# A change to a kernel

A Trainium2 kernel in raw Bass. Each change is traced through the code before it is run; then its result is given, and at the end why.

## The inputs

From the reference program:

~~~python
kernel_name = 'mk_xattn_ffn_d2_seqx_r4_3f2755'
~~~

The reference program's inputs, by name, type and shape:

~~~text
x: float32 [16, 128, 512]
ctx_2048: float32 [16, 128, 512]
L0_xattn_w_in: float32 [384, 128]
L0_xattn_b_in: float32 [384]
L0_xattn_w_out: float32 [128, 128]
L0_xattn_b_out: float32 [128]
L0_xattn_w_ct: float32 [128, 128]
L0_xattn_b_ct: float32 [128]
L0_ffn_weight1: bfloat16 [1408, 512]
L0_ffn_weight2: bfloat16 [1408, 512]
L0_ffn_weight3: bfloat16 [512, 1408]
L1_xattn_wq: float32 [512, 512]
L1_xattn_bq: float32 [512]
L1_xattn_wkv: float32 [1024, 512]
L1_xattn_bkv: float32 [1024]
L1_xattn_wp: float32 [512, 512]
L1_xattn_bp: float32 [512]
L1_ffn_gate_w: float32 [32, 512]
L1_ffn_bias: float32 [32]
L1_ffn_w_gate: float32 [32, 256, 512]
L1_ffn_w_up: float32 [32, 256, 512]
L1_ffn_w_down: float32 [32, 512, 256]
L1_ffn_sg: float32 [256, 512]
L1_ffn_su: float32 [256, 512]
L1_ffn_sd: float32 [512, 256]
~~~

## The kernel

This version passes the check below. Parts that the changes do not touch are left out, as marked.

~~~python
import math
from contextlib import ExitStack
import concourse.bass as bass
from concourse import mybir
ALU = mybir.AluOpType
ACT = mybir.ActivationFunctionType
AX = mybir.AxisListType
F32 = mybir.dt.float32
F16 = mybir.dt.float16
BF16 = mybir.dt.bfloat16
U32 = mybir.dt.uint32
P = 128
NB, S, D = 16, 128, 512
# ... lines 14 to 21 left out
FT = FF // P
KT = D // P
BLK = 64
WCOL = 3 * FF * D // P
# ... lines 26 to 31 left out
NE, TOPK = 32, 6
# ... lines 33 to 49 left out
def phase_layer0_attention(nc, T, I):
    ctx = ExitStack()
    sb = lambda n, s, d: ctx.enter_context(nc.sbuf_tensor(n, s, d))
    T["used"] = []
    dma_sem = lambda n: T["ctx"].enter_context(nc.semaphore(n))
    def sem(n):
        T["used"].append(ctx.enter_context(nc.semaphore(n)))
        return T["used"][-1]
    x, wn = T["x"], T["wn"]
    ident, identb = T["ident"], T["identb"]
# ... lines 60 to 65 left out
    bias = sb("bias0", [P, 5], F32)
    bv_row = sb("bv_row", [P, P], F32)
    mask = sb("band_mask", [P, 2, WIN], BF16)
    stats = sb("stats", [P, NB, 6], F32)
    mv = sb("mv", [P, NB, 2], F32)
    std = sb("std", [P, NB, 1], F32)
    rstd = sb("rstd", [P, NB, 1], F32)
# ... lines 73 to 84 left out
    ot = sb("o_t", [P, D], F32)
# ... lines 86 to 128 left out
    s_ctx = [dma_sem("a_ctx0"), dma_sem("a_ctx1")]
    s_c, s_cx, s_ko, s_sc = sem("a_const"), sem("a_const_pool"), sem("a_k_ones"), sem("a_sc")
    s_st, s_mv, s_std, s_rstd = sem("a_bn"), sem("a_mv"), sem("a_std"), sem("a_rstd")
# ... lines 132 to 138 left out
    s_vp, s_v = sem("a_v_proj"), sem("a_v")
# ... lines 140 to 176 left out
    with nc.Block() as block:
# ... lines 178 to 230 left out
        def _(pool):
# ... lines 232 to 243 left out
            def load_nf(m):
                src = I[("nf_w1", "nf_w2", "nf_w3")[m]]
# ... lines 246 to 402 left out
        def _(pe):
# ... lines 404 to 427 left out
            def scores(u, b, g, c):
# ... lines 429 to 435 left out
                for k in range(2):
                    kt = 2 * kp + k
# ... lines 438 to 441 left out
            def pv(u, b, g, kp):
# ... lines 443 to 445 left out
                for k in range(2):
                    kt = 2 * kp + k
# ... lines 448 to 467 left out
            def ct(i):
# ... lines 469 to 614 left out
        def _(dve):
# ... lines 616 to 622 left out
            def row_scale(k, lo, hi):
                dve.wait_ge(s_std, k + 2)
                dve.reciprocal(rstd[:, lo:hi], std[:, lo:hi]).then_inc(s_rstd, 1)
                dve.wait_ge(s_rstd, k + 1)
                mean = mv[:, lo:hi, 0:1] if k < 2 else negmean[:, lo:hi]
                dve.scalar_tensor_tensor(out=nmr[:, lo:hi], in0=mean, scalar=-1.0 if k < 2 else 1.0, in1=rstd[:, lo:hi],
                                         op0=ALU.mult, op1=ALU.mult).then_inc(s_nmr, 1)
# ... lines 630 to 644 left out
            def gated(i, b):
                dve.wait_ge(s_ro, i + 1)
                dve.wait_ge(s_ctx[b], 8 * (i - b) + 16)
                ge(dve, s_ct, i)
                dve.tensor_tensor(yy[:], ro[:], ctx_sb[:, b, :], ALU.mult).then_inc(s_y, 1)
            def v_copy(i, b):
                dve.wait_ge(s_vp, i + 1)
                ge(dve, s_pv, 4 * i - 4)
                dve.tensor_tensor(va[:, b, :, :, 0:D0], G[0][:].rearrange("p (t h d) -> p t h d", t=QT, d=D0),
                                  bv_row[:].rearrange("p (o h d) -> p o h d", o=1, d=D0).broadcast_to((P, QT, H0, D0)),
                                  ALU.add).then_inc(s_v, 1)
# ... lines 656 to 679 left out
            def o_norm(i, g):
# ... lines 681 to 684 left out
                dve.reciprocal(rs[:].rearrange("p (a o) -> p a o", o=1), o4[:, :, D0:D0 + 1]).then_inc(s_rs, 1)
# ... lines 686 to 749 left out
            dve.tensor_reduce(sc1[:, 0:MNB], blocked(wn[:, 0:MCOL]), AX.X, ALU.max, apply_absolute_value=True).then_inc(s_am, 1)
# ... lines 751 to 844 left out
            def next_stats(lo, hi):
                for b in range(lo, hi):
                    dve.bn_stats(T["stats"][:, b, :], x[:, b, :]).then_inc(s_st, 1)
# ... lines 848 to 855 left out
def layer_norm_stats(dve, x, b, stats, mv, s_st, s_mv):
    dve.bn_stats(stats[:, b, :], x[:, b, :]).then_inc(s_st, 1)
    dve.wait_ge(s_st, b + 1)
    dve.bn_aggr(mv[:, b, :], stats[:, b, :]).then_inc(s_mv, 1)
def attention_weights(nc, ctx):
    sb = lambda n, s, d: ctx.enter_context(nc.sbuf_tensor(n, s, d))
    sem = lambda n: ctx.enter_context(nc.semaphore(n))
    return {
        "nat": sb("c_wnat", [P, 2, KT, D], F32),
        "int": sb("c_wint", [P, 2, KT, D], BF16),
        "absmax": sb("c_wam", [P, 2, KT], F32),
        "scale": sb("c_wscale", [P, 2, KT], F32),
        "recip": sb("c_wrecip", [P, 2, KT], F32),
        "diag": sb("c_diag", [P, KT, P], F32),
        "kv": sb("c_wkv", [P, KT, 2 * D], F32),
# ... lines 871 to 877 stand in the diff
        sp.dma_start(W["nat"][:, m, :, :], I[name].rearrange("(o p) n -> p o n", p=P)).then_inc(W["s_w"], 16)
    sp.dma_start(W["kv"][:], I["wkv_t"].rearrange("(k p) n -> p k n", p=P)).then_inc(W["s_wr"], 16)
    sp.dma_start(W["bqk"][:, 0:KT], I["bq"]).then_inc(W["s_wr"], 16)
# ... lines 881 to 886 stand in the diff
    if part < 2:
        dve.wait_ge(W["s_w"], 32)
        dve.tensor_reduce(W["absmax"][:, part], nat[:, part], AX.X, ALU.max, apply_absolute_value=True).then_inc(s_wi, 1)
    elif part == 2:
        dve.wait_ge(s_wi, 2)
        dve.tensor_scalar(W["scale"][:], W["absmax"][:], 1.0 / 127.0, 1e-8, ALU.mult, ALU.max).then_inc(s_wi, 1)
        dve.wait_ge(s_wi, 3)
        dve.reciprocal(W["recip"][:], W["scale"][:]).then_inc(s_wi, 1)
    elif part < 5:
        m = part - 3
        dve.wait_ge(s_wi, 4)
        for t in range(KT):
            op = dve.tensor_scalar(nat[:, m, t, :], nat[:, m, t, :], W["recip"][:, m, t:t + 1], RND, ALU.mult, ALU.add)
        op.then_inc(s_wi, 1)
    elif part < 7:
        m = part - 5
        dve.wait_ge(s_wi, 5 + m)
        dve.tensor_scalar(W["int"][:, m], nat[:, m], -RND, None, ALU.add).then_inc(W["s_wch"], 1)
    elif part == 7:
        for t in range(KT):
            op = dve.tensor_scalar(W["diag"][:, t, :], ident[:], W["scale"][:, 1, t:t + 1], None, ALU.mult)
        op.then_inc(W["s_wch"], 1)
    else:
        dve.tensor_scalar(W["scale"][:, 0, :], W["scale"][:, 0, :], D1 ** -0.5, None, ALU.mult).then_inc(s_wi, 1)
def phase_layer0_ffn(nc, T, I, W):
    ctx = ExitStack()
    sb = lambda n, s, d: ctx.enter_context(nc.sbuf_tensor(n, s, d))
    sem = lambda n: ctx.enter_context(nc.semaphore(n))
    x, wn, ident, identb, ones = T["x"], T["wn"], T["ident"], T["identb"], T["ones"]
    XS = 2048.0
    GT = 4
# ... lines 918 to 920 left out
    LAST = FT - 1
    w12 = sb("w12_t", [P, 2, KT, FF], BF16)
    w3 = sb("w3_t", [P, FT, D], BF16)
    stats = sb("f_stats", [P, GT, 6], F32)
    mv = sb("f_mv", [P, GT, 2], F32)
    std = sb("f_std", [P, GT, 1], F32)
    rstd = sb("f_rstd", [P, GT, 1], F32)
# ... lines 928 to 933 left out
    hinv = sb("f_h_unscale", [P, 1], F32)
    hs = sb("f_h_scale", [P, 1], F32)
    sa = sb("f_silu", [P, 2, N], F32)
    hf = sb("f_h", [P, 2, N], F32)
    hp = sb("f_hparts", [P, 2, 2, N], F16)
    PS = [ctx.enter_context(nc.psum_tensor(f"f_ps{k}", [P, 512], F32)) for k in range(8)]
    A, B, O = PS[0:2], PS[2:4], PS[4:8]
    XBANK = [A[1], B[1], A[0], B[0]]
    s_i16, s_st, s_mv, s_std, s_rstd = (sem(n) for n in ("f_id", "f_bn", "f_mv", "f_std", "f_rstd"))
    s_wm, s_wmm, s_hs = sem("f_wmax_step"), sem("f_wmax_mm"), sem("f_h_scale_step")
    s_wT, s_wTa, s_wTd = sem("f_w_turn"), sem("f_w_copy_act"), sem("f_w_copy_dve")
# ... lines 945 to 947 left out
    s_o, s_x2, s_st3 = sem("f_out"), sem("f_x2"), sem("f_x2_stats")
# ... lines 949 to 951 left out
    def tile_banks():
        out = []
        for ft in range(0, FT, 2):
            for m in range(2):
                out.append([(m * 5632 + f * D + kt * P, m, f) for f in range(ft, min(ft + 2, FT)) for kt in range(KT)])
        for ft in range(0, FT, 2):
# ... lines 958 to 960 left out
    NW = len(banks)
# ... lines 962 to 973 left out
    def bank16(r, dt):
        return r[:].bitcast(dt)
    def copy_weights(copy, p):
        n = order[p][1]
        m, f0, cnt = banks[n][0][1], banks[n][0][2], len(banks[n])
        src = bank16(PS[place(p)], BF16)[:, 0:cnt * P].rearrange("p (f k c) -> p f k c", k=KT, c=P)
# ... lines 980 to 983 left out
        return copy(dst, src)
    def copy_rows(copy, bank, gi, t):
        return copy(xt[:, :, :, bass.ds(gi * N + t * P, P)], bank16(bank, F16).rearrange("p (q k c) -> p q k c", q=2, k=KT))
    with nc.Block() as block:
# ... lines 988 to 993 stand in the diff
            used = sorted(s.num for s in T["used"])
            assert used == list(range(used[0], used[-1] + 1))
            pool.sem_clear(range(used[0], used[-1] + 1))
        @block.tensor
        def _(pe):
            def turn_rows(bank, gi, t):
                pe.wait_ge(s_lo, GT * gi + t + 1)
                for q in range(2):
                    for kt in range(KT):
                        mm = pe.transpose(bank16(bank, F16)[:, (q * KT + kt) * P:(q * KT + kt + 1) * P],
                                          xp[:, t, q, kt * P:(kt + 1) * P], ident16[:])
                mm.then_inc(s_xT, 1)
            pe.transpose(PS[7][0:2, 0:P], T["wmax"][:], ident[:]).then_inc(s_wmm, 1)
            for p, (what, n, _, _) in enumerate(order):
# ... lines 1008 to 1016 left out
                mm.then_inc(s_wT, 1)
                if p == 6:
                    pe.wait_ge(s_wm, 2)
                    pe.matmul(PS[7][:, 0:2], ones[0:2, :], wmd[:], start=True, stop=True).then_inc(s_wmm, 1)
# ... lines 1021 to 1023 left out
            def hidden(n, g, ft, par):
# ... lines 1025 to 1027 left out
                pe.wait_ge(s_h, n + (FREE if ft == 0 else 1))
# ... lines 1029 to 1035 left out
            def down(n, g, ft, par):
                pe.wait_ge(s_h1, n + 1)
                pe.wait_ge(s_h2, n + FREE + 1)
                for t in range(GT):
                    if ft == 0:
                        pe.wait_ge(s_x2, GT * g + t + 1)
                    for q in range(2):
                        mm = pe.matmul(O[t][:], hp[:, par, q, t * P:(t + 1) * P], w3[:, ft, :],
                                       start=(ft == 0 and q == 0), stop=(ft == LAST and q == 1))
                mm.then_inc(s_o, 1)
            def body(g, last):
                for ft in range(FT):
                    n = g * FT + ft
                    hidden(n, g, ft, ft % 2)
                    if ft >= 1:
                        down(n - 1, g, ft - 1, (ft - 1) % 2)
                n = g * FT + LAST
                if not last:
                    pe.wait_ge(s_h, n + FREE)
                    turn_rows(XBANK[0], g + 1, 0)
                    turn_rows(XBANK[1], g + 1, 1)
                    pe.wait_ge(s_h, n + FREE + 1)
# ... lines 1058 to 1064 stand in the diff
            def root(gi):
                act.wait_ge(s_mv, GT * gi + GT)
                ge(act, s_rstd, 2 * gi)
                act.activation(std[:], mv[:, :, 1:2], ACT.Sqrt, bias=T["eps"][:, 0:1]).then_inc(s_std, 1)
            turned = 0
            for p, (what, n, _, _) in enumerate(order):
# ... lines 1071 to 1074 left out
                if what == "wa":
                    act.wait_ge(s_wT, turned)
                    copy_weights(copy, p).then_inc(s_wTa, 1)
                elif what == "x" and n % 2 == 0:
                    act.wait_ge(s_xT, n + 1)
                    copy_rows(copy, PS[place(p)], 0, n).then_inc(s_xTa, 1)
            def tile(n, ft, par):
                act.wait_ge(s_ab, 2 * n + 1)
                act.wait_ge(s_h, n + (FREE if ft == 0 else 1))
                act.activation(sa[:, par, :], A[par][:], ACT.Silu, scale=1.0 / XS).then_inc(s_si, 1)
                act.wait_ge(s_h, n + FREE + 1)
                act.wait_ge(s_o, n + (FREE if ft == 0 else 1))
                act.activation(hp[:, par, 0, :], hf[:, par, :], ACT.Copy).then_inc(s_h1, 1)
            def body(g, last):
                for ft in range(FT):
# ... lines 1090 to 1100 stand in the diff
                dve.memset(hf[:, 0, k:k + 1], 0.0).then_inc(s, FREE)
            dve.memset(hf[:, 1, 0:1], 0.0).then_inc(s_x2, GT)
            dve.memset(hf[:, 1, 1:2], 0.0).then_inc(s_st, GT)
            def rows(gi, t):
                return x[:, bass.ds(GT * gi + t, 1), :].rearrange("p o d -> p (o d)")
            def row_stats(gi, t):
                ge(dve, s_n, GT * gi)
                dve.bn_stats(stats[:, t, :], rows(gi, t)).then_inc(s_st, 1)
                dve.wait_ge(s_st, GT * gi + t + 1)
                dve.nop(nofuse=True)
                dve.bn_aggr(mv[:, t, :], stats[:, t, :]).then_inc(s_mv, 1)
            def invert(gi):
                dve.wait_ge(s_std, gi + 1)
                dve.reciprocal(rstd[:], std[:]).then_inc(s_rstd, 1)
                dve.wait_ge(s_rstd, 2 * gi + 1)
                dve.tensor_scalar(rstd[:], rstd[:], XS, None, ALU.mult).then_inc(s_rstd, 1)
                dve.wait_ge(s_rstd, 2 * gi + 2)
            def split_rows(gi, t):
# ... lines 1119 to 1122 left out
                dve.tensor_scalar(xn[:, t % 2, :], rows(gi, t), mv[:, t, 0:1], rstd[:, t, :], ALU.subtract, ALU.mult).then_inc(s_n, 1)
# ... lines 1124 to 1127 left out
            for t in range(GT):
                dve.bn_aggr(mv[:, t, :], T["stats"][:, t, :]).then_inc(s_mv, 1)
            dve.wait_ge(s_wmm, 1)
            dve.tensor_reduce(wm[:], PS[7][0:2, 0:P], AX.X, ALU.max).then_inc(s_wm, 1)
# ... lines 1132 to 1137 left out
            dve.tensor_copy(hs[:], PS[7][:, 0:1]).then_inc(s_wm, 1)
            dve.wait_ge(s_wm, 3)
            dve.tensor_tensor(hinv[:], hs[:], PS[7][:, 1:2], ALU.mult).then_inc(s_hs, 1)
# ... lines 1141 to 1143 left out
            dve.reciprocal(hs[:], hinv[:]).then_inc(s_hs, 1)
# ... lines 1145 to 1148 left out
            for p, (what, n, _, _) in enumerate(order):
                if what != "x":
                    turned += 1
                if what == "wd":
                    dve.wait_ge(s_wT, turned)
                    copy_weights(dve.tensor_copy, p).then_inc(s_wTd, 1)
                elif what == "x" and n % 2 == 1:
                    dve.wait_ge(s_xT, n + 1)
                    copy_rows(dve.tensor_copy, PS[place(p)], 0, n).then_inc(s_xTd, 1)
            def tile(n, ft, par):
                dve.wait_ge(s_ab, 2 * n + 2)
                dve.wait_ge(s_si, n + 1)
                dve.wait_ge(s_h2, n + (FREE if ft == 0 else 1))
                dve.scalar_tensor_tensor(out=hf[:, par, :], in0=B[par][:], scalar=hs[:, 0:1], in1=sa[:, par, :],
                                         op0=ALU.mult, op1=ALU.mult).then_inc(s_h, 1)
                dve.wait_ge(s_h1, n + 1)
                dve.tensor_tensor(hp[:, par, 1, :], hf[:, par, :], hp[:, par, 0, :], ALU.subtract).then_inc(s_h2, 1)
            def body(g, last):
# ... lines 1167 to 1172 stand in the diff
                        if ft < GT:
                            row_stats(g + 1, ft)
                        elif ft == GT + 1:
                            invert(g + 1)
                        elif ft > GT + 1 and ft < 2 * GT + 2:
                            split_rows(g + 1, ft - GT - 2)
# ... lines 1179 to 1181 left out
                        copy_rows(dve.tensor_copy, XBANK[t], g + 1, t).then_inc(s_xTd, 1)
                dve.wait_ge(s_o, FT * g + FT + FREE)
# ... lines 1184 to 1190 stand in the diff
    ctx.close()
def phase_layer1_attention(nc, T, I, W):
    ctx = ExitStack()
    sb = lambda n, s, d: ctx.enter_context(nc.sbuf_tensor(n, s, d))
    sem = lambda n: ctx.enter_context(nc.semaphore(n))
    x, ident, identb, ones = T["x"], T["ident"], T["identb"], T["ones"]
    H, DH, SCALE = H1, D1, D1 ** -0.5
    GB = 2
    GN = GB * P
# ... lines 1200 to 1212 stand in the diff
    xq = sb("c_xq", [P, 2, D], BF16)
    sxd = sb("c_sx_diag", [P, 2, P], F32)
    xqt = sb("c_xq_t", [P, KT, GN], BF16)
    sx_row = sb("c_sx_row", [P, GN], F32)
    qs = sb("c_q_scaled", [P, 2, GN], F32)
    qt = sb("c_q_t", [P, 2, KT, GN], F32)
    kbd = sb("c_k_diag", [P, 2, KT, GB, 4, P], F32)
# ... lines 1220 to 1230 left out
    oqt = sb("c_oq_t", [P, KT, P], BF16)
    od = sb("c_out", [P, D], F32)
    SB = [ctx.enter_context(nc.psum_tensor(f"c_s{k}", [P, 4, P], F32)) for k in range(2)]
# ... lines 1234 to 1247 stand in the diff
    def ge(e, s, val):
        if not isinstance(val, int) or val > 0:
# ... lines 1250 to 1257 left out
            body(NG - 2 + k, k, False, k == 1)
    def bank16(r):
# ... lines 1260 to 1285 stand in the diff
                pool.tensor_tensor(x[:, i, :], x[:, i, :], bp_row[:], ALU.add).then_inc(s_bp, 1)
            with pool.Fori(0, NB) as i:
                add_bp(i)
        @block.tensor
# ... lines 1290 to 1297 stand in the diff
            def k_proj(g, par, ot):
                bank, at = k_at(ot)
                if ot == 0:
                    pe.wait_ge(s_ctx[par], 8 * (g - par) + 16)
                    ge(pe, s_qs, 2 * g - 1)
                elif ot == 2:
                    pe.wait_ge(s_vc, 2 * g + 2)
# ... lines 1305 to 1307 left out
                for kt in range(KT):
                    mm = pe.matmul(bank[:, at], wkv[:, kt, ot * P:(ot + 1) * P], ct[:, par, kt, :],
                                   start=(kt == 0), stop=(kt == KT - 1))
                mm.then_inc(s_k, 1)
            def v_proj(g, par, bb, half):
                if half == 0:
                    if bb == 0:
                        ge(pe, s_qs, 2 * g)
                    else:
                        pe.wait_ge(s_kc, 4 * g + 2)
                for kt in (2 * half, 2 * half + 1):
                    mm = pe.matmul(R[1 - bb][:], ct[:, par, kt, bb * P:(bb + 1) * P], wkv[:, kt, D:2 * D],
                                   start=(kt == 0), stop=(kt == KT - 1), skip_group_check=True)
                if half == 1:
                    mm.then_inc(s_v, 1)
            def xq_turn(g, bb):
                if bb == 0:
                    pe.wait_ge(s_vc, 2 * g + 1)
# ... lines 1326 to 1335 left out
            def q_proj(g, half):
                if half == 0:
                    pe.wait_ge(s_kc, 4 * g + 3)
                else:
                    pe.wait_ge(s_kc, 4 * g + 4)
# ... lines 1341 to 1345 left out
                mm.then_inc(s_q, 1)
            def piece(g, par, k):
                if k == 0:
                    k_proj(g, par, 0)
                    k_proj(g, par, 1)
                elif k == 1:
                    v_proj(g, par, 0, 0)
                elif k == 2:
                    v_proj(g, par, 0, 1)
                    v_proj(g, par, 1, 0)
                elif k == 3:
                    v_proj(g, par, 1, 1)
                    xq_turn(g, 0)
                elif k == 4:
                    xq_turn(g, 1)
                    sx_rows()
                    k_proj(g, par, 2)
                    k_proj(g, par, 3)
                elif k == 6:
                    q_proj(g, 0)
                elif k == 7:
                    q_proj(g, 1)
# ... lines 1368 to 1382 left out
            def o_turn(i):
                pe.wait_ge(s_oc, i + 1)
                ge(pe, s_os, i)
                for t in range(KT):
                    mm = pe.transpose(R[2][:, t * P:(t + 1) * P], oc[:, t * P:(t + 1) * P], ident[:])
                mm.then_inc(s_on, 1)
            def oq_turn(i):
                pe.wait_ge(s_oq, i + 1)
                for t in range(KT):
                    mm = pe.transpose(bank16(R[2])[:, t * P:(t + 1) * P], oq[:, t * P:(t + 1) * P], identb[:])
                mm.then_inc(s_oqT, 1)
            def out(i):
                pe.wait_ge(s_oqc, i + 1)
# ... lines 1396 to 1415 stand in the diff
                for bb in range(GB):
                    i = 2 * g + bb
                    par1, bb1 = (par, 0) if bb == 1 else (1 - par, 1)
                    start = first and bb == 0
                    if bb == 0:
                        pe.wait_ge(s_kc, 4 * g + 4)
                        pe.wait_ge(s_vc, 2 * g + 2)
                    for ot in range(KT):
                        n = 4 * i + ot
                        if bb == 0 and ot % 2 == 0:
                            pe.wait_ge(s_qb, 2 * g + ot // 2 + 1)
# ... lines 1427 to 1456 left out
            o_turn(NB - 1)
            oq_turn(NB - 1)
# ... lines 1459 to 1466 stand in the diff
                m, t = n // KT, n % KT
# ... lines 1468 to 1475 stand in the diff
                bank, at = k_at(ot)
                act.wait_ge(s_k, 4 * g + max(ot + 1, 2))
                for j in range(4):
                    rows = slice(32 * j, 32 * j + 32)
                    op = act.activation(kbd[rows, par, ot, :, j, :],
                                        bank[rows, at].rearrange("p (b m) -> p b m", b=GB),
                                        ACT.Identity, bias=bqk[rows, KT + ot:KT + ot + 1])
                op.then_inc(s_kc, 1)
# ... lines 1484 to 1491 left out
            def sx_copy(g):
                ge(act, s_qs, 2 * g)
                act.activation(sx_row[:], R[1][:, GN:2 * GN], ACT.Copy).then_inc(s_sxc, 1)
            def q_bias(g, par, half):
                act.wait_ge(s_qs, 2 * g + half + 1)
# ... lines 1497 to 1499 left out
                op.then_inc(s_qb, 1)
            def piece(g, par, k):
                if k == 0:
                    k_copy(g, par, 0)
                elif k == 1:
                    k_copy(g, par, 1)
                elif k == 3:
                    xq_copy(g, 0)
                elif k == 4:
                    xq_copy(g, 1)
                    sx_copy(g)
                    k_copy(g, par, 2)
                elif k == 5:
                    k_copy(g, par, 3)
            def o_copy(i):
                act.wait_ge(s_pv, 4 * i + 4)
                ge(act, s_on, i)
                act.activation(oc[:], OB[:], ACT.Copy).then_inc(s_oc, 1)
            def oq_copy(i):
                act.wait_ge(s_oqT, i + 1)
                ge(act, s_out, i)
                act.activation(oqt[:], bank16(R[2])[:, 0:D].rearrange("p (k c) -> p k c", c=P), ACT.Copy).then_inc(s_oqc, 1)
# ... lines 1522 to 1532 stand in the diff
                    start = first and bb == 0
                    for ot in range(KT):
# ... lines 1535 to 1543 left out
                        for j in range(4):
                            op = act.activation(pr[:, ot % 2, j, :], SB[ot % 2][:, j, :], ACT.Exp, bias=nm[:, ot % 2, j:j + 1],
# ... lines 1546 to 1551 left out
                        if not last:
                            piece(g + 1, 1 - par, 4 * bb + ot)
            pairs(act, body)
            oq_copy(NB - 2)
            o_copy(NB - 1)
# ... lines 1557 to 1568 stand in the diff
                c0 = QS * i
                ge(dve, s_sx, g)
                ge(dve, s_xq, i)
                dve.tensor_scalar(xn[:], x[:, i, :], mv[:, i, 0:1], rstd[:, i, :], ALU.subtract, ALU.mult).then_inc(s_ch, 1)
                dve.wait_ge(s_ch, c0 + 1)
                dve.tensor_reduce(am[:, 0:1], xn[:], AX.X, ALU.max, apply_absolute_value=True).then_inc(s_ch, 1)
                dve.wait_ge(s_ch, c0 + 2)
                dve.tensor_scalar(am[:, 1:2], am[:, 0:1], 1.0 / 127.0, 1e-8, ALU.mult, ALU.max).then_inc(s_ch, 1)
                dve.wait_ge(s_ch, c0 + 3)
                dve.reciprocal(rr[:], am[:, 1:2]).then_inc(s_ch, 1)
                dve.tensor_scalar(sxd[:, bb, :], ident[:], am[:, 1:2], None, ALU.mult)
            def row_round(g, bb):
                i = 2 * g + bb
                c0 = QS * i
                dve.wait_ge(s_ch, c0 + 4)
                dve.tensor_scalar(xn[:], xn[:], rr[:, 0:1], RND, ALU.mult, ALU.add).then_inc(s_ch, 1)
                dve.wait_ge(s_ch, c0 + 5)
                dve.tensor_scalar(xq[:, bb, :], xn[:], -RND, None, ALU.add).then_inc(s_xq, 1)
            def v_copy(g, par, bb):
                dve.wait_ge(s_v, 2 * g + bb + 1)
                dve.tensor_tensor(v[:, par, bb, :], R[1 - bb][:], bv_row[:], ALU.add).then_inc(s_vc, 1)
            def q_scale(g, half):
                dve.wait_ge(s_q, 2 * g + half + 1)
# ... lines 1592 to 1597 left out
                op.then_inc(s_qs, 1)
            def early_piece(g, par, k):
                if k == 3:
                    v_copy(g, par, 0)
                elif k == 4:
                    v_copy(g, par, 1)
            def late_piece(g, k):
                if k == 0:
                    row_scale(g, 0)
                elif k == 1:
                    row_round(g, 0)
                    row_scale(g, 1)
                elif k == 2:
                    row_round(g, 1)
                elif k == 6:
                    q_scale(g, 0)
            def take_max(n, ot):
                dve.wait_ge(s_S, n + 1)
                ge(dve, s_ex, n - 1)
                dve.tensor_reduce(nm[:, ot % 2, :], SB[ot % 2][:], AX.X, ALU.max, negate=True).then_inc(s_nm, 1)
            def p_copy(n, k):
                dve.wait_ge(s_T, n + 1)
                ge(dve, s_pv, n - 1)
                dve.tensor_copy(pt[:, k % 2, :], TB[k % 2][:]).then_inc(s_pc, 1)
            OS = 4
            def o_norm(i, bb):
# ... lines 1624 to 1626 left out
                dve.reciprocal(rs[:], sm[:, bb, :]).then_inc(s_rs, 1)
# ... lines 1628 to 1633 left out
            def o_round(i, bb):
# ... lines 1635 to 1639 left out
                dve.reciprocal(orr[:], oam[:, bb, :]).then_inc(s_och, 1)
# ... lines 1641 to 1645 left out
            def out_scale(i, bb):
                dve.wait_ge(s_out, i + 1)
                ge(dve, s_x3, i)
                dve.scalar_tensor_tensor(out=od[:], in0=R[2][:], scalar=oam[:, bb, 0:1], in1=wp_row[:],
                                         op0=ALU.mult, op1=ALU.mult).then_inc(s_os, 1)
            def add_x(i):
                dve.wait_ge(s_os, i + 1)
                dve.wait_ge(s_bp, i + 1)
# ... lines 1654 to 1665 stand in the diff
                    i = 2 * g + bb
                    start = first and bb == 0
                    for ot in range(KT):
# ... lines 1669 to 1674 left out
                        if not last:
                            early_piece(g + 1, 1 - par, 4 * bb + ot)
# ... lines 1677 to 1698 left out
def phase_layer1_moe(nc, T, I, out):
    ctx = ExitStack()
    sb = lambda n, s, d: ctx.enter_context(nc.sbuf_tensor(n, s, d))
    sem = lambda n: ctx.enter_context(nc.semaphore(n))
# ... lines 1703 to 1707 left out
    GT = 4 * P
# ... lines 1709 to 1728 left out
    def load_gu(sp, e, par):
        sp.dma_start(wg[:, par], I["ex_gu"][bass.ds(e, 1)].rearrange("o p k c -> (o p) k c")).then_inc(s_wg[par], 16)
    def load_down(sp, e, par):
        sp.dma_start(wd[:, par], I["ex_d"][bass.ds(e, 1)].rearrange("o p k c -> (o p) k c")).then_inc(s_wd[par], 16)
    sgu = sb("d_sgu", [P, KT, 2 * FI], F32)
    sd = sb("d_sdown", [P, IT, D], F32)
    bias = sb("d_bias", [P, NE], F32)
    lg = sb("d_logits", [P, NB, NE], F32)
    first = ExitStack()
    sbf = lambda n, s, d: first.enter_context(nc.sbuf_tensor(n, s, d))
    gwt = sbf("d_gate_t", [P, KT, NE], F32)
    mv = sbf("d_mv", [P, NB, 2], F32)
    std = sbf("d_std", [P, NB, 1], F32)
    rstd = sbf("d_rstd", [P, NB, 1], F32)
    lgt = sbf("d_logits_t", [P, GT], F32)
    TB = [first.enter_context(nc.psum_tensor(f"d_t{k}", [P, D], F32)) for k in range(2)]
    LG = first.enter_context(nc.psum_tensor("d_lg", [P, GT], F32))
    LT = first.enter_context(nc.psum_tensor("d_lt", [P, GT], F32))
    s_st, s_mv, s_std, s_rstd, s_h, s_t, s_tc = (sem(n) for n in
        ("d_bn", "d_mv_done", "d_std_done", "d_rstd_done", "d_h_done", "d_h_turn", "d_h_copy"))
    s_lg, s_lgc, s_lt = sem("d_logit_mm"), sem("d_logit_copy"), sem("d_logit_turn")
    with nc.Block() as block:
        @block.sync
        def _(sp):
            sp.dma_start(gwt[:], I["gate_t"].rearrange("(k p) e -> p k e", p=P)).then_inc(s_w, 16)
            sp.dma_start(bias[:], row(I["gate_bias"])).then_inc(s_w, 16)
            sp.dma_start(sgu[:], I["sh_gu"]).then_inc(s_w, 16)
            sp.dma_start(sd[:], I["sh_d"]).then_inc(s_w, 16)
# ... lines 1757 to 1783 left out
        def _(act):
            act.wait_ge(s_mv, 1)
            act.activation(std[:], mv[:, :, 1:2], ACT.Sqrt, bias=T["eps"][:, 0:1]).then_inc(s_std, 1)
            for b in range(NB):
                act.wait_ge(s_t, b + 1)
                act.activation(ht[:, :, b * P:(b + 1) * P], TB[b % 2][:].rearrange("p (k c) -> p k c", c=P), ACT.Copy).then_inc(s_tc, 1)
# ... lines 1790 to 1792 left out
        def _(dve):
            for b in range(NB):
                op = dve.bn_aggr(mv[:, b, :], T["stats"][:, b, :])
            op.then_inc(s_mv, 1)
            dve.wait_ge(s_std, 1)
            dve.reciprocal(rstd[:], std[:]).then_inc(s_rstd, 1)
            dve.wait_ge(s_rstd, 1)
            for b in range(NB):
                dve.tensor_scalar(h[:, b, :], x[:, b, :], mv[:, b, 0:1], rstd[:, b, :], ALU.subtract, ALU.mult).then_inc(s_h, 1)
# ... lines 1802 to 1836 left out
    GB = [ctx.enter_context(nc.psum_tensor(f"d_sg{k}", [P, GT], F32)) for k in range(2)]
    UB = [ctx.enter_context(nc.psum_tensor(f"d_su{k}", [P, GT], F32)) for k in range(2)]
    YB = [ctx.enter_context(nc.psum_tensor(f"d_sy{k}", [P, D], F32)) for k in range(2)]
# ... lines 1840 to 1844 left out
    LAST = YB + GB
    H2 = D // 2
    rows_of = [slice(0, S0), slice(0, S1)]
    s_k, s_ch, s_act, s_pos = sem("d_const"), sem("d_route_step"), sem("d_route_act"), sem("d_pos_mm")
# ... lines 1849 to 1869 left out
    with nc.Block() as block:
        @block.gpsimd
        def _(pool):
            pool.memset(val[:, :, NE:], UNUSED).then_inc(s_k, 1)
            pool.iota(iof[:], [[1, CAP]], base=0, channel_multiplier=0, allow_small_or_imprecise_dtypes=True).then_inc(s_k, 1)
            pool.iota(dump[:], [[S0, 2]], base=NB * P, channel_multiplier=1, allow_small_or_imprecise_dtypes=True).then_inc(s_k, 1)
            pool.memset(oneb[:], 1.0).then_inc(s_k, 1)
            pool.memset(lsb[:], 0.0).then_inc(s_k, 1)
            pool.wait_ge(s_k, 5)
            pool.affine_select(out=tri[:], in_=oneb[:], compare_op=ALU.is_ge, fill=0.0, base=-1,
                               pattern=[[1, P]], channel_multiplier=-1).then_inc(s_k, 1)
            pool.tensor_copy(ios[:], iof[:]).then_inc(s_k, 1)
# ... lines 1882 to 2319 left out
def build(nc, I, out, stop=9):
    with ExitStack() as ctx:
        sb = lambda n, s, d: ctx.enter_context(nc.sbuf_tensor(n, s, d))
        T = {
# ... lines 2324 to 2326 left out
            "identb": sb("identb", [P, P], BF16),
            "ones": sb("ones", [P, P], F32),
            "eps": sb("eps", [P, 1], F32),
            "stats": sb("x_stats", [P, NB, 6], F32),
            "wmax": sb("nf4_wmax", [P, 2], F32),
        }
        with nc.sbuf_tensor("nf4_w", [P, WCOL], BF16) as wn, ExitStack() as ahead:
            T["wn"] = wn
            phase_layer0_attention(nc, T, I)
            W = attention_weights(nc, ahead)
# ... lines 2337 to 2385 left out
def kernel(**inputs):
# ... lines 2387 to 2390 left out
    I = {k[3:]: nc.dram_tensor(k, v.shape, mybir.dt.from_np(v.dtype), kind="ExternalInput").ap() for k, v in arrays.items()}
# ... lines 2392 to 2395 left out
~~~

## The check

Each version is built for the chip and then run in the instruction-level simulator with its race detector on. The run must end, and the outputs must be finite and agree with the reference within bounds. A version can fail by a data race, a semaphore race, a deadlock, NaN or inf, wrong values, a read of memory that it has not written, or a refusal by the build. The simulator fills memory that was never written with NaN and refuses most reads of bytes that still belong to an earlier tile.

## Change 1, to the kernel above

~~~diff
--- before.py
+++ after.py
@@ -871,7 +871,13 @@
         "bqk": sb("c_bqk", [P, 2 * KT], F32),
         "bv": sb("c_bv", [P, D], F32),
         "bp": sb("c_bp", [P, D], F32),
+        "wq_t": sb("c_wq_t", [P, KT, D], BF16),
+        "mv": sb("c_mv", [P, NB, 2], F32),
+        "std": sb("c_std", [P, NB, 1], F32),
+        "rstd": sb("c_rstd", [P, NB, 1], F32),
         "s_w": sem("c_w"), "s_wr": sem("c_wrow_in"), "s_wch": sem("c_w_int"), "s_wi": sem("c_w_step"),
+        "s_wT": sem("c_w_turn"), "s_wc": sem("c_w_copy"), "s_ctx": [sem("c_ctx0"), sem("c_ctx1")], "s_k": sem("c_k_mm"),
+        "s_mv": sem("c_mv_done"), "s_std": sem("c_std_done"), "s_rstd": sem("c_rstd_done"),
     }
 def load_attention_weights(sp, W, I):
     for m, name in enumerate(("wq", "wp")):
@@ -881,6 +887,13 @@
     sp.dma_start(W["bqk"][:, KT:2 * KT], I["bk"]).then_inc(W["s_wr"], 16)
     sp.dma_start(W["bv"][:], row(I["bv"])).then_inc(W["s_wr"], 16)
     sp.dma_start(W["bp"][:], row(I["bp"])).then_inc(W["s_wr"], 16)
+CG = 2 * P
+EARLY = NB - 4
+def context_tiles(T):
+    return T["wn"][:].bitcast(F32)[:, 0:2 * KT * CG].rearrange("p (a k t) -> p a k t", a=2, k=KT)
+def load_context(sp, T, I, W, g, par):
+    src = I["ctx_t"].rearrange("(k p) t -> p k t", p=P)
+    sp.dma_start(context_tiles(T)[:, par, :, :], src[:, :, bass.ds(g * CG, CG)]).then_inc(W["s_ctx"][par], 16)
 WEIGHT_PARTS = 9
 def round_attention_weights(dve, W, ident, part):
     nat, s_wi = W["nat"], W["s_wi"]
@@ -988,6 +1001,8 @@
         @block.sync
         def _(sp):
             load_attention_weights(sp, W, I)
+            sp.wait_ge(s_wT, NW)
+            load_context(sp, T, I, W, 0, 0)
         @block.gpsimd
         def _(pool):
             pool.tensor_copy(ident16[:], ident[:]).then_inc(s_i16, 1)
@@ -1058,7 +1073,24 @@
                     turn_rows(XBANK[2], g + 1, 2)
                     turn_rows(XBANK[3], g + 1, 3)
                 down(n, g, LAST, LAST % 2)
+            def weight_turn(n):
+                for kt in range(KT):
+                    mm = pe.transpose(bank16(PS[n], BF16)[:, kt * P:(kt + 1) * P], W["int"][:, 0, n, kt * P:(kt + 1) * P], identb[:])
+                mm.then_inc(W["s_wT"], 1)
+            def first_k(ot):
+                for kt in range(KT):
+                    mm = pe.matmul(PS[5][:, ot * CG:(ot + 1) * CG], W["kv"][:, kt, ot * P:(ot + 1) * P], context_tiles(T)[:, 0, kt, :],
+                                   start=(kt == 0), stop=(kt == KT - 1))
+                mm.then_inc(W["s_k"], 1)
             groups(pe, body)
+            pe.wait_ge(W["s_wch"], 2)
+            for n in range(KT):
+                weight_turn(n)
+            pe.wait_ge(W["s_wr"], 16 * 5)
+            pe.wait_ge(W["s_ctx"][0], 16)
+            pe.wait_ge(s_x2, NB + 2)
+            for ot in range(2):
+                first_k(ot)
         @block.scalar
         def _(act):
             copy = lambda d, s: act.activation(d, s, ACT.Copy)
@@ -1090,11 +1122,17 @@
                     tile(g * FT + ft, ft, ft % 2)
                     if ft == 4 and not last:
                         root(g + 1)
+                    if ft == 4 and last:
+                        act.wait_ge(W["s_mv"], 1)
+                        act.activation(W["std"][:, 0:EARLY], W["mv"][:, 0:EARLY, 1:2], ACT.Sqrt, bias=T["eps"][:, 0:1]).then_inc(W["s_std"], 1)
                 if not last:
                     for t in (0, 2):
                         act.wait_ge(s_xT, GT * (g + 1) + t + 1)
                         copy_rows(copy, XBANK[t], g + 1, t).then_inc(s_xTa, 1)
             groups(act, body)
+            for n in range(KT):
+                act.wait_ge(W["s_wT"], n + 1)
+                copy(W["wq_t"][:, :, n * P:(n + 1) * P], bank16(PS[n], BF16)[:, 0:D].rearrange("p (k c) -> p k c", c=P)).then_inc(W["s_wc"], 1)
         @block.vector
         def _(dve):
             for k, s in enumerate((s_h, s_h2, s_o)):
@@ -1167,6 +1205,14 @@
                 for ft in range(FT):
                     tile(g * FT + ft, ft, ft % 2)
                     if last:
+                        if ft == 0:
+                            dve.wait_ge(s_st3, EARLY)
+                            for b in range(EARLY):
+                                op = dve.bn_aggr(W["mv"][:, b, :], T["stats"][:, b, :])
+                            op.then_inc(W["s_mv"], 1)
+                        if ft == LAST:
+                            dve.wait_ge(W["s_std"], 1)
+                            dve.reciprocal(W["rstd"][:, 0:EARLY], W["std"][:, 0:EARLY]).then_inc(W["s_rstd"], 1)
                         if 1 <= ft <= WEIGHT_PARTS:
                             round_attention_weights(dve, W, ident, ft - 1)
                     else:
@@ -1184,7 +1230,7 @@
                 for t in range(GT):
                     dve.scalar_tensor_tensor(out=rows(g, t), in0=O[t][:], scalar=hinv[:, 0:1], in1=rows(g, t),
                                              op0=ALU.mult, op1=ALU.add).then_inc(s_x2, 1)
-                for t in range(GT):
+                for t in range(0 if last else GT):
                     dve.wait_ge(s_x2, GT * g + GT + t + 1)
                     dve.bn_stats(T["stats"][:, bass.ds(GT * g + t, 1), :].rearrange("p o s -> p (o s)"), rows(g, t)).then_inc(s_st3, 1)
             groups(dve, body)
@@ -1200,13 +1246,10 @@
     NG = NB // GB
     w_int, w_s, diag, wkv, bqk, bv_row, bp_row = (W[k] for k in ("int", "scale", "diag", "kv", "bqk", "bv", "bp"))
     s_w, s_wr, s_wch = W["s_w"], W["s_wr"], W["s_wch"]
-    wq_t = sb("c_wq_t", [P, KT, D], BF16)
+    wq_t, mv, std, rstd = (W[k] for k in ("wq_t", "mv", "std", "rstd"))
     wp_t = sb("c_wp_t", [P, KT, D], BF16)
     wp_row = sb("c_wp_row", [P, D], F32)
-    mv = sb("c_mv", [P, NB, 2], F32)
-    std = sb("c_std", [P, NB, 1], F32)
-    rstd = sb("c_rstd", [P, NB, 1], F32)
-    ct = sb("c_ctx_t", [P, 2, KT, GN], F32)
+    ct = context_tiles(T)
     xn = sb("c_xn", [P, D], F32)
     am = sb("c_am", [P, 2], F32)
     rr = sb("c_rr", [P, 1], F32)
@@ -1234,14 +1277,12 @@
     TB = [ctx.enter_context(nc.psum_tensor(f"c_t{k}", [P, 4 * P], F32)) for k in range(2)]
     OB = ctx.enter_context(nc.psum_tensor("c_ob", [P, D], F32))
     R = [ctx.enter_context(nc.psum_tensor(f"c_r{k}", [P, D], F32)) for k in range(3)]
-    s_wT, s_wc, s_wrow = (sem(n) for n in ("c_w_turn", "c_w_copy", "c_w_row"))
-    s_ctx = [sem("c_ctx0"), sem("c_ctx1")]
-    s_z = sem("c_zero")
-    s_st, s_mv, s_std, s_rstd = (sem(n) for n in ("c_bn", "c_mv_done", "c_std_done", "c_rstd_done"))
+    s_wT, s_wc, s_ctx, s_k, s_mv, s_std, s_rstd = (W[k] for k in ("s_wT", "s_wc", "s_ctx", "s_k", "s_mv", "s_std", "s_rstd"))
+    s_wrow, s_z, s_st, s_st4 = (sem(n) for n in ("c_w_row", "c_zero", "c_bn", "c_bn_late"))
     s_ch, s_xq = sem("c_quant_step"), sem("c_xq_done")
     s_xqT, s_xqc, s_sx, s_sxc = (sem(n) for n in ("c_xq_turn", "c_xq_copy", "c_sx_row_mm", "c_sx_copy"))
-    s_q, s_qs, s_qb, s_k, s_kc, s_v, s_vc = (sem(n) for n in
-        ("c_q_mm", "c_q_scale", "c_q_bias", "c_k_mm", "c_k_copy", "c_v_mm", "c_v_copy"))
+    s_q, s_qs, s_qb, s_kc, s_v, s_vc = (sem(n) for n in
+        ("c_q_mm", "c_q_scale", "c_q_bias", "c_k_copy", "c_v_mm", "c_v_copy"))
     s_S, s_nm, s_ex, s_T, s_pc, s_pv = (sem(n) for n in ("c_scores", "c_max", "c_exp", "c_p_turn", "c_p_copy", "c_pv"))
     s_oc, s_on, s_rs, s_om, s_och, s_oq = (sem(n) for n in ("c_o_copy", "c_o_turn", "c_o_rs", "c_o_norm", "c_o_step", "c_oq_done"))
     s_oqT, s_oqc, s_out, s_os, s_x3, s_bp = (sem(n) for n in ("c_oq_turn", "c_oq_copy", "c_out_mm", "c_out_scale", "c_x3", "c_bp_add"))
@@ -1260,26 +1301,25 @@
         return r[:].bitcast(BF16)
     def k_at(ot):
         return (R[1], slice(0, GN)) if ot == 3 else (R[0], slice((ot % 2) * GN, (ot % 2 + 1) * GN))
-    WB = SB + TB + [OB]
+    WB = SB + TB
     def w_bank(n):
         b = WB[n % len(WB)]
         return (b[:].rearrange("p a c -> p (a c)") if b in SB else b[:]).bitcast(BF16)
-    ctx_t = I["ctx_t"].rearrange("(k p) t -> p k t", p=P)
     with nc.Block() as block:
         @block.sync
         def _(sp):
             def load(g, par):
                 ge(sp, s_k, 4 * g - 4)
                 ge(sp, s_v, 2 * g - 2)
-                sp.dma_start(ct[:, par, :, :], ctx_t[:, :, bass.ds(g * GN, GN)]).then_inc(s_ctx[par], 16)
-            load(0, 0)
+                load_context(sp, T, I, W, g, par)
             def body(g, par, first, last):
                 if not last:
                     load(g + 1, 1 - par)
             pairs(sp, body)
         @block.gpsimd
         def _(pool):
-            pool.memset(kbd[:], 0.0).then_inc(s_z, 1)
+            for par in range(2):
+                pool.memset(kbd[:, par], 0.0).then_inc(s_z, 1)
             pool.wait_ge(s_wr, 16 * 5)
             def add_bp(i):
                 pool.wait_ge(s_xq, i + 1)
@@ -1290,8 +1330,7 @@
         def _(pe):
             def weight_turn(n):
                 m, t = n // KT, n % KT
-                if n >= len(WB):
-                    pe.wait_ge(s_wc, n - len(WB) + 1)
+                pe.wait_ge(s_wc, n - len(WB) + 1)
                 for kt in range(KT):
                     mm = pe.transpose(w_bank(n)[:, kt * P:(kt + 1) * P], w_int[:, m, t, kt * P:(kt + 1) * P], identb[:])
                 mm.then_inc(s_wT, 1)
@@ -1396,20 +1435,16 @@
                 for t in range(KT):
                     mm = pe.matmul(R[2][:], oqt[:, t, :], wp_t[:, t, :], start=(t == 0), stop=(t == KT - 1))
                 mm.then_inc(s_out, 1)
-            pe.wait_ge(s_wch, 2)
-            for n in range(len(WB)):
+            v_proj(0, 0, 0, 0)
+            v_proj(0, 0, 0, 1)
+            for n in range(KT, 2 * KT):
                 weight_turn(n)
             pe.wait_ge(s_wch, 3)
             for t in range(KT):
                 mm = pe.matmul(R[2][:, t * P:(t + 1) * P], ones[:], diag[:, t, :], start=True, stop=True)
             mm.then_inc(s_wrow, 1)
-            pe.wait_ge(s_wr, 16 * 5)
-            piece(0, 0, 0)
-            for n in range(len(WB), 2 * KT):
-                weight_turn(n)
-            for k in range(1, 8):
-                if k == 6:
-                    pe.wait_ge(s_wc, KT)
+            v_proj(0, 0, 1, 0)
+            for k in range(3, 8):
                 piece(0, 0, k)
             pe.wait_ge(s_wc, 2 * KT + 1)
             def body(g, par, first, last):
@@ -1459,8 +1494,6 @@
             out(NB - 1)
         @block.scalar
         def _(act):
-            act.wait_ge(s_mv, 1)
-            act.activation(std[:], mv[:, :, 1:2], ACT.Sqrt, bias=T["eps"][:, 0:1]).then_inc(s_std, 1)
             act.wait_ge(s_wr, 16 * 5)
             act.mul(bqk[:, 0:KT], bqk[:, 0:KT], SCALE).then_inc(s_std, 1)
             def weight_copy(n):
@@ -1468,8 +1501,6 @@
                 act.wait_ge(s_wT, n + 1)
                 act.activation((wq_t, wp_t)[m][:, :, t * P:(t + 1) * P],
                                w_bank(n)[:, 0:D].rearrange("p (k c) -> p k c", c=P), ACT.Copy).then_inc(s_wc, 1)
-            for n in range(len(WB)):
-                weight_copy(n)
             act.wait_ge(s_z, 1)
             act.wait_ge(s_std, 2)
             def k_copy(g, par, ot):
@@ -1522,11 +1553,14 @@
             for k in range(8):
                 piece(0, 0, k)
                 if k == 1:
-                    for n in range(len(WB), 2 * KT):
+                    for n in range(KT, 2 * KT):
                         weight_copy(n)
                     act.wait_ge(s_wrow, 1)
                     act.activation(wp_row[:], R[2][:], ACT.Copy).then_inc(s_wc, 1)
+            act.wait_ge(s_mv, 2)
+            act.activation(std[:, EARLY:NB], mv[:, EARLY:NB, 1:2], ACT.Sqrt, bias=T["eps"][:, 0:1]).then_inc(s_std, 1)
             q_bias(0, 0, 0)
+            act.wait_ge(s_z, 2)
             def body(g, par, first, last):
                 for bb in range(GB):
                     i = 2 * g + bb
@@ -1557,12 +1591,6 @@
             oq_copy(NB - 1)
         @block.vector
         def _(dve):
-            for b in range(NB):
-                op = dve.bn_aggr(mv[:, b, :], T["stats"][:, b, :])
-            op.then_inc(s_mv, 1)
-            dve.wait_ge(s_std, 1)
-            dve.reciprocal(rstd[:], std[:]).then_inc(s_rstd, 1)
-            dve.wait_ge(s_rstd, 1)
             QS = 5
             def row_scale(g, bb):
                 i = 2 * g + bb
@@ -1654,12 +1682,24 @@
                 dve.tensor_tensor(x[:, i, :], x[:, i, :], od[:], ALU.add).then_inc(s_x3, 1)
                 dve.wait_ge(s_x3, i + 1)
                 dve.bn_stats(T["stats"][:, bass.ds(i, 1), :].rearrange("p o s -> p (o s)"), x[:, bass.ds(i, 1), :].rearrange("p o d -> p (o d)")).then_inc(s_st, 1)
+            dve.wait_ge(s_rstd, 1)
             dve.wait_ge(s_wr, 16 * 5)
-            for k in range(3):
-                late_piece(0, k)
-            for k in range(8):
-                early_piece(0, 0, k)
+            row_scale(0, 0)
+            row_round(0, 0)
+            v_copy(0, 0, 0)
+            row_scale(0, 1)
+            row_round(0, 1)
+            v_copy(0, 0, 1)
+            for b in range(EARLY, NB):
+                dve.bn_stats(T["stats"][:, b, :], x[:, b, :]).then_inc(s_st4, 1)
+            dve.wait_ge(s_st4, NB - EARLY)
+            for b in range(EARLY, NB):
+                op = dve.bn_aggr(mv[:, b, :], T["stats"][:, b, :])
+            op.then_inc(s_mv, 1)
             q_scale(0, 0)
+            dve.wait_ge(s_std, 3)
+            dve.reciprocal(rstd[:, EARLY:NB], std[:, EARLY:NB]).then_inc(s_rstd, 1)
+            dve.wait_ge(s_rstd, 2)
             dve.wait_ge(s_wc, 2 * KT + 1)
             def body(g, par, first, last):
                 for bb in range(GB):
~~~

### Trace

1. Hunks in order.
- `attention_weights`: adds `wq_t`, `mv`, `std`, `rstd` and the semaphores `s_wT`, `s_wc`, `s_ctx`, `s_k`, `s_mv`, `s_std`, `s_rstd`, all living across both phases.
- New `context_tiles` (an F32 view of `wn`), `load_context`, `EARLY = 12`.
- FFN sync: waits `s_wT >= NW`, then loads context group 0.
- FFN tensor: after `groups`, four weight turns into `PS[0..3]`, then two `first_k` products into `PS[5]`.
- FFN scalar: Sqrt for rows 0..11 in the last group, then four `wq_t` copies.
- FFN vector: `bn_aggr` of rows 0..11 at ft 0, reciprocal at ft LAST, and no `bn_stats` for the last group.
- Attention: names moved to W, `WB` reduced to four banks, `kbd` memset split, prologues of TensorE, ScalarE and VectorE reordered.

2. Space. `wn` holds WCOL = 3*FF*D/128 bf16 columns. The banks use `m * 5632`, so FF*KT = 5632, FF = 1408, FT = 11, WCOL = 16896 columns, 33792 bytes. The context view takes 2*4*256 = 2048 fp32, 8192 bytes. It fits inside. W gains 4096 bytes for `wq_t` plus 256 bytes of statistics during the FFN. FFN tiles seen: `w12` 11264 columns, 22528 B; `w3` 11264 B; the W tiles `nat` 16 KiB, `int` 8 KiB, `kv` 16 KiB. The total cannot be formed from the printed lines, and the growth is 4.25 KiB there. In the attention phase `ct` leaves its own place (8192 B) but `wn` must stay allocated: `with nc.sbuf_tensor("nf4_w"...) as wn, ExitStack() as ahead`. `ahead` was already entered above `wn`, so stack order keeps `wn` below W until W ends; whether the attention call is inside the with is left out, but W's life there implies it.

3. Who still reads `wn` when context 0 lands? The turns of FFN weights read `wn` on TensorE, each followed by `mm.then_inc(s_wT, 1)`, one per weight bank. Is NW the number of increments? `NW = len(banks)` and each bank that is not "x" is turned once. `s_wT` at NW means all turns finished. The gpsimd `load_nf` writes belong to the earlier phase. `wmax` is a separate tensor. The context load is ordered. In that FFN scope `s_wT` is the FFN's own semaphore ("f_w_turn"), while `W["s_wT"]` is "c_w_turn"; the names do not collide.

4. PE after `groups`: `weight_turn(n)` writes PS[0..3], the A and B banks. Last readers: ACT Silu of A[par], DVE of B[par]. PE's last instruction is `down(n, g, LAST, ...)`, which waits `s_h1 >= n+1` and `s_h2 >= n+FREE+1` with n = 43. `s_h2` follows the DVE subtract, which waits on `s_h1`, which waits on `s_h >= n+FREE+1`, incremented by the DVE read of B; that read waits `s_si` (the A read). Tile 42 is covered by the in-order queues and counts. So all four banks are free. `W["s_wch"] >= 2`: parts 5 and 6 of `round_attention_weights` increment it, at ft 6 and 7; `int` for m = 0 is complete.

5. `first_k` writes PS[5] = O[1]. Readers of O[1]: the final DVE `scalar_tensor_tensor` for t = 1, incrementing `s_x2`. `s_x2` begins with GT = 4 from the memset, then 16 increments; t = 1 of the last group makes 4 + 12 + 2 = 18. The wait is `NB + 2` = 18. It matches exactly. DVE on O[2], O[3] is other banks. PS[5] at allocation: eight banks PS[0..7]; the attention order is SB 0,1; TB 2,3; OB 4; R[0] 5, R[1] 6, R[2] 7. So PS[5] is R[0], and `k_at(0)`, `k_at(1)` are R[0] columns 0..255 and 256..511. This agrees with `first_k`. The second group's `start` clears bits on the bank, but the first is complete by then.

6. PS[0..3] equals SB0, SB1, TB0, TB1, matching `WB`. ACT copies in the FFN read them after `s_wT` and bring `s_wc` to 4. In attention, `weight_turn(n)` for n = 4..7 waits `s_wc >= n - 3`, 1..4, then `weight_copy` waits `s_wT >= 5..8`. ACT increments `s_wc` to 8, then 9 from `wp_row`; `2*KT+1` = 9 holds.

7. Statistics. DVE at ft 0 of the last group: `dve.wait_ge(s_st3, EARLY)` with 12; `s_st3` gets 4 for each of three groups, 12, when no initial offset exists (the memsets at the start name `s_h, s_h2, s_o`, `s_x2`, `s_st`). Are these increments earlier on DVE? Yes, at the end of groups 0..2. ACT at ft 4 waits `W["s_mv"] >= 1`; DVE reaches it first. DVE at LAST waits `W["s_std"] >= 1`; ACT's Sqrt came at ft 4. Is another reader waiting on `s_st3 >= 16`? Such a wait could sit only in lines left out; `s_st3` is printed only here.

8. Is the group loop dynamic with last unrolled? `last` is a Python flag in `body`, and g is an int in the last trip, so the added code is emitted once.

9. Semaphore `s_std` in attention: 1 from the FFN, `act.mul` makes 2, late Sqrt makes 3. `act.wait_ge(s_std, 2)` and `dve.wait_ge(s_std, 3)` agree. `s_mv` 1 then 2; `s_rstd` 1 then 2. The Sqrt precedes `q_bias(0,0,0)`, and DVE's `q_scale(0,0)` precedes its own wait on 3: q_scale needs `s_q >= 1`, PE `q_proj(0,0)` needs `s_kc >= 3` and the turned xq; ACT's `piece` loop ends before its `s_mv` wait. DVE signals `s_mv` before `q_scale`. No cycle there.

10. Prologue of PE: `v_proj(0,0,0,0)`: `ge(pe, s_qs, 0)` skipped; writes R[1], bank 6. Then the turns, which need only `s_wc`, at 4 already. `wp_row` products into R[2]. `v_proj(0,0,1,0)` waits `s_kc >= 2`: ACT `piece(0,0,0..1)` gives k_copy 0,1, needing `s_k >= 2`, given by the FFN. R[0] is then free. `piece 3` does `v_proj(..1,1)`, then `xq_turn(0,0)` waiting `s_vc >= 1`. DVE order: row_scale 0, row_round 0, v_copy 0, row_scale 1 with `ge(dve, s_sx, 0)` skipped and `ge(dve, s_xq, 1)`, row_round 1, v_copy 1. All earlier producers exist. Does `xq_turn` overwrite R[2] while `wp_row` is read? Its bank is left out. `piece` 4 calls `sx_rows` into R[1]; DVE v_copy 0 has released it through `s_vc`.

11. Late `bn_stats` reads `x` rows 12..15 after the FFN, but Pool's `add_bp(i)` changes `x[:, i]` only after `s_xq >= i+1`; rows 12..15 come far later. `T["stats"]` rows 12..15 are next written by `add_x` after. `rstd` rows 12..15 are written before `body` begins.

12. Context loads: `load(1, 1)` with `ge(sp, s_k, 0)` skipped writes par 1 of `wn`, bytes 4096..8191; all FFN readers are done. `load(2, 0)` waits `s_k >= 4`, `s_v >= 2`, the same totals as before since the two `first_k` increments replace `k_proj` 0 and 1.

13. `kbd` halves: `s_z` 1 for par 0, 2 before `body`, and Pool is one queue, so 1 names the first. In the body `k_copy` par 1 follows `s_z >= 2`. Pool's `s_z` writes a core-partitioned tile, and each memset completes before its increment.

14. Weighing: the riskiest new access is `first_k` into PS[5], closed by `pe.wait_ge(s_x2, NB + 2)`; next is the DMA over `wn`, closed by `sp.wait_ge(s_wT, NW)`. No fault was met in the printed lines; residual doubt is FFN space and the left-out `xq_turn`. The forecast is a pass.

Verdict before the run: it passes the check (chance of passing: 75 in 100).

### Result

The version read memory that it had not written, or went out of bounds.

~~~text
RuntimeError: Attempt to read data for psum tensor c_r0 (id: 22) accessed memory that's potentially conflicting with
  - f_ps5 (line 952, 
~~~

## Trying a fix

The message says that a read through PSUM tensor `c_r0` meets bytes still held by `f_ps5`, allocated on line 952; the rest is cut. `first_k` writes both K products into `PS[5]`, named `f_ps5`. `phase_layer0_ffn` then closes its context, and attention allocates `R[0]`, named `c_r0`, over that bank. Change 1 removed `piece(0, 0, 0)`, which wrote `R[0]`, so `k_copy(0, 0, 0)` reads bytes that only `f_ps5` wrote. For the check, an equal bank number does not turn bytes that one tensor wrote into another tensor's. The repair must supply one tensor that lives through both phases. `W` already spans them, while recomputing K in attention would undo the early product. `PS[0..3]` need no such care: their turned weights are copied into `W["wq_t"]` before the FFN closes. The context stays in tensor `wn`.

~~~diff
--- before.py
+++ after.py
@@ -872,4 +872,5 @@
         "bv": sb("c_bv", [P, D], F32),
         "bp": sb("c_bp", [P, D], F32),
+        "r0": ctx.enter_context(nc.psum_tensor("c_r0", [P, D], F32)),
         "wq_t": sb("c_wq_t", [P, KT, D], BF16),
         "mv": sb("c_mv", [P, NB, 2], F32),
@@ -950,5 +951,5 @@
     hf = sb("f_h", [P, 2, N], F32)
     hp = sb("f_hparts", [P, 2, 2, N], F16)
-    PS = [ctx.enter_context(nc.psum_tensor(f"f_ps{k}", [P, 512], F32)) for k in range(8)]
+    PS = [W["r0"] if k == 5 else ctx.enter_context(nc.psum_tensor(f"f_ps{k}", [P, 512], F32)) for k in range(8)]
     A, B, O = PS[0:2], PS[2:4], PS[4:8]
     XBANK = [A[1], B[1], A[0], B[0]]
@@ -1277,5 +1278,5 @@
     TB = [ctx.enter_context(nc.psum_tensor(f"c_t{k}", [P, 4 * P], F32)) for k in range(2)]
     OB = ctx.enter_context(nc.psum_tensor("c_ob", [P, D], F32))
-    R = [ctx.enter_context(nc.psum_tensor(f"c_r{k}", [P, D], F32)) for k in range(3)]
+    R = [W["r0"]] + [ctx.enter_context(nc.psum_tensor(f"c_r{k}", [P, D], F32)) for k in range(1, 3)]
     s_wT, s_wc, s_ctx, s_k, s_mv, s_std, s_rstd = (W[k] for k in ("s_wT", "s_wc", "s_ctx", "s_k", "s_mv", "s_std", "s_rstd"))
     s_wrow, s_z, s_st, s_st4 = (sem(n) for n in ("c_w_row", "c_zero", "c_bn", "c_bn_late"))
~~~

`first_k` and `k_copy` now name the same live tensor, so the read finds its own written bytes. Each phase still holds eight banks: seven local ones and the shared one. The shared bank moves to the front, but all others keep their relative order. SBUF and semaphore counts are unchanged. The risks are a left-out PSUM allocation made while `W` lives, likely none, and a later fault in the reordered prologue that this one hid. Chance of passing: 85 in 100.

The patched version passed the check.

The pass confirms that one tensor spanning both phases removes the refusal, and that the prologue hides no second fault the check sees; it was not run on a chip. It does not show which instruction read `c_r0`; `k_copy` is inferred. The patch adds no wait and keeps the early products, but one PSUM bank stays reserved while `W` lives. Every product is computed, ordered and read as before, only under one name and in another bank. If the two old names did share a bank, the patch therefore quiets the check and mends nothing that a chip would meet; what it adds is that the match no longer rests on where two allocations happen to land. The try's "must supply one tensor" is too strict: copying the products into an SBUF tensor of `W` before the FFN closes, as is done for `wq_t`, would also avoid the refused read. That was not run.

## Why change 1 failed

The check's own statement decides: most reads of bytes that still belong to an earlier tile are refused, this one among them, whatever semaphores say. Before the change, `piece(0, 0, 0)` wrote the K products inside the attention phase, under the name that `k_copy` reads.

On a chip PSUM data stays until overwritten (the PSUM page says nothing resets it within a process). If both names sit in one bank, as the message's conflict indicates, the values would be there: only the checker objects. Not run.

The trace in hindsight. Step 5 went wrong. It argued "So PS[5] is R[0]" from allocation order and took equal bytes as enough, concluding "This agrees with `first_k`." It never asked under which tensor the bytes were written and under which they were read. Two separate `psum_tensor` calls are printed, and the FFN's `ctx.close()` stands between them. Step 10 is right that the FFN brings `s_k` to 2, but it too went on without asking in which tensor `k_copy` finds the products.

Step 6 holds on this point: the attention turns write the shared banks under their new names before `weight_copy` reads them, and `wq_t` is in `W`.

Step 14 named `first_k` into `PS[5]` as the riskiest access but closed it with `s_x2`, which orders engines only. The patched version keeps that wait and makes writer and reader share one tensor.

To carry over. When a change moves a producer into an earlier phase but leaves its consumer in a later one, check that both use the same tensor object, not merely the same bank, or that the data is copied to a tensor that lives on before the first one closes; a semaphore and a matching address do not satisfy a checker that tracks ownership.
